# A change to a kernel

A Trainium2 kernel in raw Bass. Each change is traced through the code before it is run; then its result is given, and at the end why.

## The inputs

The reference program's inputs, by name, type and shape:

~~~text
L0_attn_x: float32 [1, 2048, 128]
L0_attn_ln1_w: float32 [128]
L0_attn_mu_r: float32 [128]
L0_attn_mu_k: float32 [128]
L0_attn_mu_v: float32 [128]
L0_attn_mu_w: float32 [128]
L0_attn_mu_g: float32 [128]
L0_attn_Wr: float32 [128, 128]
L0_attn_Wk: float32 [128, 128]
L0_attn_Wv: float32 [128, 128]
L0_attn_Wg: float32 [128, 128]
L0_attn_Wo: float32 [128, 128]
L0_attn_w0: float32 [128]
L0_attn_wA: float32 [128, 64]
L0_attn_wB: float32 [64, 128]
L0_attn_u: float32 [16, 8]
L0_attn_gn_w: float32 [16, 8]
L0_attn_gn_b: float32 [16, 8]
L0_attn_ln2_w: float32 [128]
L0_attn_ffn_w1: float32 [128, 512]
L0_attn_ffn_w2: float32 [512, 128]
L0_ffn_w_switch: float32 [128, 8]
L0_ffn_b_switch: float32 [8]
L0_ffn_w1: float32 [8, 128, 512]
L0_ffn_b1: float32 [8, 512]
L0_ffn_w2: float32 [8, 512, 128]
L0_ffn_b2: float32 [8, 128]
L0_c: float32 [1, 128]
L0_wmod: float32 [128, 768]
L1_attn_in_proj_w: float32 [512, 128]
L1_attn_conv_w: float32 [256, 1, 4]
L1_attn_conv_b: float32 [256]
L1_attn_x_proj_w: float32 [296, 256]
L1_attn_dt_proj_w: float32 [256, 8]
L1_attn_dt_proj_b: float32 [256]
L1_attn_A_log: float32 [256, 16]
L1_attn_D_param: float32 [256]
L1_attn_out_proj_w: float32 [128, 256]
L1_ffn_gate_w: float32 [16, 128]
L1_ffn_expert_bias: float32 [16]
L1_ffn_w_gate: float32 [16, 128, 128]
L1_ffn_w_up: float32 [16, 128, 128]
L1_ffn_w_down: float32 [16, 128, 128]
L1_ffn_shared_gate_w: float32 [128, 128]
L1_ffn_shared_up_w: float32 [128, 128]
L1_ffn_shared_down_w: float32 [128, 128]
L1_c: float32 [1, 128]
L1_wmod: float32 [128, 768]
~~~

## The kernel

This version passes the check below. Parts that the changes do not touch are left out, as marked.

~~~python
import itertools
from contextlib import ExitStack
import concourse.bass as bass
from concourse import mybir
P = 128
T = 2048
N = 512
NCH = T // N
WD_AT = 38600
ARENA_W = WD_AT + 3 * 17 * P
NT = T // P
H, DK = 16, 8
# ... lines 13 to 19 left out
NS = 16
DI = 2
KC = 4
DTR = 8
E1, TOPK = 16, 8
NQ = NCH * NS
TURNS = NCH * (E1 + 1)
LAG = 4
LAST = NCH - 1
# ... lines 29 to 31 left out
def by_turn(*parts):
    table = {}
    for q, name, i in sorted(itertools.chain(*parts), key=lambda item: item[0]):
        table.setdefault(q, []).append((name, i))
    return table
SIDE_AT = {
    "pe": by_turn(chain("pe", [(5, "m_half"), (6, "m_out"), (7, "centre_x"), (8, "centreF"), (9, "varF"), (13, "g_router")]),
                  [(18, "Du0", 1), (19, "Du1", 1), (34, "Du0", 2), (50, "Du0", LAST), (51, "Du1", LAST)],
                  [(62, "g_router", 1), (45, "g_turn", 0), (NQ + 9, "g_turn", 1), (NQ + 15, "g_turn", 2), (NQ + 28, "g_turn", LAST)],
                  [(NQ + 8, "m_half", LAST), (NQ + 8, "m_out", LAST), (NQ + 11, "centreF", LAST), (NQ + 13, "varF", LAST), (NQ + 17, "g_router", LAST)]),
    "act": by_turn(chain("act", [(2, "y_copy"), (6, "gam"), (7, "sqF"), (9, "rsF"), (11, "modF"), (12, "g_act"), (12, "x_hi")]),
                   [(63, "g_act", 1), (46, "turned", 0), (NQ + 10, "turned", 1), (NQ + 16, "turned", 2), (NQ + 29, "turned", LAST)],
                   [(NQ + 11, "sqF", LAST), (NQ + 14, "rsF", LAST), (NQ + 16, "modF", LAST), (NQ + 18, "g_act", LAST), (NQ + 19, "x_hi", LAST)]),
    "dve": by_turn(chain("dve", [(10, "normF")]), [(NQ + 5, "gated", LAST), (NQ + 9, "x_mamba", LAST), (NQ + 15, "normF", LAST)],
                   [(start + k // pace, f"gating{k}", i) for i, (start, pace) in enumerate(((28, 1), (NQ + 1, 4), (NQ + 6, 1), (NQ + 20, 1))) for k in range(4)]),
    "pool": by_turn(chain("pool", [(1, "gated"), (7, "x_mamba"), (12, "x_lo")]), [(NQ + 20, "x_lo", LAST)]),
}
def side_names(name, i):
    if name.startswith("gating"):
        return G_LAST if name[-1] == "0" and i == LAST else G_STEPS[int(name[-1])]
    if name == "g_act" and i < LAST:
        return ["g_act", "g_one"]
    return SIDE_STEPS.get(name, [name])
# ... lines 55 to 62 stand in the diff
RAW_AT = {24 + 4 * k: k + 2 for k in range(WD_PARTS - 2)}
CARRY_TURNS = 2
GATE_PE = {1: [("gate0", 1)], 2: [("gate1", 1)], 3: [("gate0", 2)], 4: [("gate1a", 2)], 5: [("gate1", 2)],
           6: [("gate0a", 3)], 7: [("gate0", 3)], 8: [("gate1a", 3)], 9: [("gate1", 3)],
           10: [("z0", 2)], 11: [("z1", 2)], 12: [("z0", 3)], 13: [("z1", 3)], 14: [("z0", 1)], 15: [("z1", 1)]}
GATE_ACT = {1: ("gate", 0, 1), 2: ("gate", 1, 1), 3: ("gate", 0, 2), 5: ("gate", 1, 2), 7: ("gate", 0, 3), 9: ("gate", 1, 3),
            10: ("z", 0, 2), 11: ("z", 1, 2), 12: ("z", 0, 3), 13: ("z", 1, 3), 14: ("z", 0, 1), 15: ("z", 1, 1)}
STEP_POOL = {4: ("dtg_0", 1), 6: ("dtg_1", 1), 8: ("du_0", 1), 10: ("du_1", 1), 12: ("z0_full", 2), 14: ("z1_full", 2), 15: ("z0_full", 3), 16: ("z1_full", 3),
# ... lines 71 to 77 stand in the diff
       "dt_b0", "dt_b1", "D0", "D1", "cb0", "cb1"] + [f"cw{c}_{j}" for c in range(DI) for j in range(KC)] + \
    [f"A{c}_{n}" for c in range(DI) for n in range(NS)]
CORE = {"centre": P, "mean": P, "eye": P}
CST = {"head_sum": P, "gn_mean": P, "gn_centre": P, "reduce": 2 * 32, "spread": DK * P}
CSTB = {"iota": E0 * CAP, "tri": P, "ones": P, "rank": NT * E0, "seg": NT * E0, "iota_p": E0, "b_switch": NT * E0,
        "w_switch": E0, "b1": E0 * NF, "b2": E0 * P}
WC = {"diag": DI * P, "in": 2 * DI * P, "xp": DI * (DI * P + 3 * 2 * NS + 3 * DTR), "dtp": DI * P, "out": DI * P, "gate": E1, "g_bias": NT // NCH * E1}
BC3 = 3 * 2 * NS
XPW = DI * P + 3 * 2 * NS + 3 * DTR
DT3 = slice(BC3, BC3 + 3 * DTR)
WA = {"Wr": P, "Wk": P, "Wv": P, "Wg": P, "Wo": P, "wA": LORA, "wB": P, "w1": F, "w2": F}
def columns(widths):
    at, out = 0, {}
    for name, w in widths.items():
        out[name] = (at, w)
        at += w
    return out, at
# ... lines 95 to 115 left out
def sequences():
# ... lines 117 to 228 left out
    add(dve, [("kept_x", 0), ("kept_x", 1)], sums(0), places(3), one("xb_zero"), [("kept_x", 2)], sums(1), norm_e(0), [("kept_x", 3)], sums(2), norm_e(1), sums(3), conv(0, 0), norm_e(2), conv(1, 0), norm_e(3),
        conv(0, 1), conv(1, 1), one("dt_w"), conv(0, 2), rest(0), conv(1, 2), conv(0, 3), rest(1), conv(1, 3), one("a_neg", "st_zero"), rest(2), [("bc_hi", LAST), ("bc_r1", LAST), ("dt_hi", LAST), ("dt_parts", LAST)],
# ... lines 231 to 235 left out
    def y_names(q):
        j, y = divmod(q - LAG, NS)
        return ([("Du1", 2)] if (j, y) == (2, 0) else []) + [(f"y{y}_{c}", j) for c in range(DI)]
    for q in range(NQ + TURNS + LAG_E):
        i, n = divmod(q, NS)
        m = q - NQ
        mi, e = divmod(m, E1 + 1)
        if q < NQ:
            decs = [(f"dec{n}_0", i), (f"dec{n}_1", i)]
            act += decs
            if q in MID_AT:
                act.append(("bc_mid", MID_AT[q]))
            pe.append((f"b{n}", i))
            if q < LAG:
                pe += GATE_PE.get(q, [])
            if q == 0:
                pe += [("Du0", 0), ("Du1", 0)]
# ... lines 253 to 261 stand in the diff
            pe.append((f"hd{(m - LAG_E) % (E1 + 1)}", (m - LAG_E) // (E1 + 1)))
        if LAG <= q and q in GATE_PE:
            pe += GATE_PE[q]
        if q < NQ:
            side_add("pe", q)
        if q in GATE_ACT:
            kind, c, j = GATE_ACT[q]
            act += [(f"gate{c}_tanh", j), (f"gate{c}_two", j)] if kind == "gate" else [(f"z{c}_tanh", j), (f"z{c}_half", j), (f"z{c}_one", j)]
        side_add("act", q)
# ... lines 271 to 276 stand in the diff
            act.append((f"h_hi{(m - 1) % (E1 + 1)}", (m - 1) // (E1 + 1)))
        if q + 1 < NQ:
            dve.append((f"dbu{(q + 1) % NS}", (q + 1) // NS))
        if q < NQ:
            dve += [(f"st{n}_0", i), (f"st{n}_1", i)]
            pool += [(f"sc{n}_0", i), (f"sc{n}_1", i)]
            if q in STEP_POOL:
                pool.append(STEP_POOL[q])
            if q in LO_AT:
                pool.append(("bc_lo", LO_AT[q]))
            if n % CARRY_TURNS == CARRY_TURNS - 1:
                pool.append((f"carry{n // CARRY_TURNS}", i))
        side_add("dve", q)
        side_add("pool", q)
        if 0 <= m < TURNS:
            dve += [(f"hh{e}", mi)] + ([(f"hw{e}", mi)] if e < E1 else [])
            pool.append((f"h_lo{e}", mi))
            if mi and e == LAG_E + 1:
                dve.append(("x_out", mi - 1))
    dve.append(("x_out", NCH - 1))
# ... lines 297 to 305 left out
def build(nc, X_in, vec_in, core_in, cst_in, wA_in, wmod_in, cstB_in, wB1_in, wB2_in, wC_in, sel_in, wD_in, out):
# ... lines 307 to 321 left out
    with ctx:
        def sb(name, shape, dt=f32):
            return ctx.enter_context(nc.sbuf_tensor(name, shape, dt))
        def sem(name):
            return ctx.enter_context(nc.semaphore(name))
# ... lines 327 to 336 left out
        c_loaded = [sem(f"c_loaded{k}") for k in range(C_RING)]
        row_loaded = [sem(f"row_loaded{k}") for k in range(W_SLOTS)]
        wd_loaded = [sem(f"wd_loaded{k}") for k in range(WD_PARTS)]
        finished = {e: sem(f"{e}_done") for e in SEQ}
        order = {e: list(steps) for e, steps in SEQ.items()}
        def upto(step, i=0):
            engine, n = count[step, i]
            return finished[engine], n
        def done(step, i=0):
            engine, n = count[step, i]
            assert order[engine].pop(0) == (step, i), (step, i)
            return finished[engine], 1
        def turn(step, q):
            return upto(step.format(q % NS), q // NS)
        def column(step, q):
            return upto(step.format(ORDER[q % DK]), q // DK)
        def expert(step, q):
            return upto(step.format(q % (E1 + 1)), q // (E1 + 1))
        def weighted(q):
            return expert("hw{}" if q % (E1 + 1) < E1 else "hh{}", q)
        X = sb("x", [P, T])
        vec = sb("vec", [P, len(VEC)])
        core = sb("core", [P, core_n])
        mod = sb("mod", [P, 12])
        mtmp = sb("mtmp", [P, 24])
# ... lines 362 to 375 stand in the diff
            return vec[:, k:k + 1]
        def area(at, n):
            return ARENA[:, at:at + n]
        def CORE_(name):
            a, w = core_at[name]
            return core[:, a:a + w]
# ... lines 382 to 393 left out
        wd_flat = over_arena("wD", WD_AT, 3 * (E1 + 1) * P, f32r)
        SV = T + 1
        S = area(0, DK * SV).rearrange("p (v t) -> p v t", v=DK)
        H1 = area(0, T + 1)
        XX = area(1 * 2052, T)
        M0 = area(2 * 2052, T)
        M1 = area(3 * 2052, T)
        at = DK * SV
# ... lines 402 to 429 left out
        HT = over_arena("h_turned", WD_AT, 2 * T, f32r).rearrange("p (s t) -> p s t", s=2)
        OH1 = over_arena("onehot", WD_AT + 2 * T, T, f32r).rearrange("p (s c) -> p s c", s=2)
        YB = over_arena("y", WD_AT, 2 * E0 * P, f32r).rearrange("p (s e m) -> p s e m", s=2, e=E0)
        Y32 = area(33000, 2 * P).rearrange("p (s m) -> p s m", s=2)
        at = DK * SV + 7 * T
        BUF = area(at, E0 * CAP)
        HS = area(at + 1024, 2 * N).rearrange("p (s f t) -> p s f t", s=2, f=NF)
        small = lambda k: area(2780 + k * P, P)
        TOKEN_ROW = [small(k)[0:NT] for k in (7, 8)]
        small3 = lambda k: small(k).rearrange("p (t e) -> p t e", e=E0)
        tiny = lambda k: area(at + 3072 + k * NT, NT)
        ST = area(0, ST_RING * N).rearrange("p (k t) -> p k t", k=ST_RING)
        te_at, xbp_at, wide_at = 8200, 12296, 16400
        assert te_at + 2 * T <= xbp_at and xbp_at + DI * (T + 3) <= wide_at
        TE = area(te_at, T)
        HC = over_arena("layer_in", WD_AT + 2 * T, T, f32)
        tanh_at = [te_at + (2 + c) * N for c in range(DI)] + [WD_AT + E0 * 2 * P + k * N for k in range(4)]
        assert tanh_at[-1] + N <= WD_AT + 2 * T
        ZT = {(c, i): over_arena(f"z_tanh{c}_{i}", tanh_at[2 * (i - 1) + c], N, f32) for i in range(1, NCH) for c in range(DI)}
        XBP = area(xbp_at, DI * (T + 3)).rearrange("p (c t) -> p c t", c=DI)
        at = wide_at
        U, Z, DTG, DU = (area(at + j * DI * T, DI * T).rearrange("p (c t) -> p c t", c=DI) for j in range(4))
        at += 4 * DI * T
# ... lines 453 to 459 stand in the diff
        raw_at = prc_at + PR_RING * N
        assert raw_at + 2 * WD_STEP * P <= wide_at
        PRC = ring(area(prc_at, PR_RING * N), PR_RING)
        WRAW = ring(area(raw_at, 2 * WD_STEP * P), 2)
        R1 = area(place_at[0], T)
        DT_HI, DT_X, DT_WHI, DT_W = (over_arena(name, at_k, n, f32r)[DT3] for name, at_k, n in
                                     (("dt_hi", place_at[0], T), ("dt_x", wide_at + 4 * DI * T + C_RING * N, T), ("dt_w_hi", 2780, DI * P), ("dt_w", WD_AT + 3 * T, DI * P)))
        SPR0 = area(te_at, DI * N).rearrange("p (c t) -> p c t", c=DI)
        def step_size(c, i):
            return SPR0[:, c, :] if i == 0 else ch(DU[:, c, :], i)
# ... lines 470 to 480 stand in the diff
        DIAG = lambda c: WC_("diag")[:, c * P:(c + 1) * P]
        GAM = lambda i: ch(DTG[:, 0, :], i)
        WEIGHT = lambda i: TF[:, i * N + 128:i * N + 192]
# ... lines 484 to 493 stand in the diff
        def scores(i, k):
            return gate_bank(i, 64 * k, 64 * (k + 1))
        def ch(buf, i, off=0):
            return buf[:, i * N + off:(i + 1) * N + off]
        def half(h, i, rows=P):
            return ps[0:rows, (4 * h + i) * N:(4 * h + i + 1) * N]
        def bank(b, lo=0, hi=P):
            return ps[lo:hi, b * N:(b + 1) * N]
        modcol = lambda layer, k: mod[:, 6 * layer + k:6 * layer + k + 1]
        SA, CA, GA, SB_, CB, GB = range(6)
        block = ctx.enter_context(nc.Block())
        def bcast(col2, e):
            return col2.unsqueeze(2).to_broadcast([P, col2.shape[1], e])
# ... lines 507 to 510 left out
        def _(sp):
# ... lines 512 to 520 left out
            sp.dma_start(sel[:], sel_in).then_inc(wc_loaded, 16)
# ... lines 522 to 532 left out
            def keep_c_rows(i):
                sp.wait_ge(*upto("bc_r1", i))
                sp.dma_start(c_rows[i * NS:(i + 1) * NS, :], ch(R1, i)[NS:2 * NS]).then_inc(c_rows_kept, 16)
            def c_row(q):
# ... lines 537 to 539 left out
                if q >= C_RING:
                    sp.wait_ge(*turn("sc{}_1", q - C_RING))
                sp.dma_start(CBR[:, q % C_RING, :], c_rows[q:q + 1, :].partition_broadcast(P)).then_inc(c_loaded[q % C_RING], 16)
            def raw_weights(k):
                if k >= 2:
                    sp.wait_ge(*upto("w_lo", k - 2))
# ... lines 546 to 561 left out
            def weight_row(i, e):
                r = i * E1 + e
                if e == 0:
                    sp.wait_ge(*upto("g_turned", i))
                    sp.dma_start(rows[i * E1:(i + 1) * E1, :], WT[i]).then_inc(rows_kept, 16)
                    sp.wait_ge(rows_kept, 16 * (i + 1))
                if r == 0:
                    sp.wait_ge(*upto("w_lo", WD_PARTS - 1))
                elif r == 3:
                    sp.wait_ge(*upto(f"sc{NS - 1}_1", NCH - 1))
                if r >= W_SLOTS:
                    sp.wait_ge(*upto(f"hw{(r - W_SLOTS) % E1}", (r - W_SLOTS) // E1))
                sp.dma_start(ROW[r % W_SLOTS], rows[i * E1 + e:i * E1 + e + 1, :].partition_broadcast(P)).then_inc(row_loaded[r % W_SLOTS], 16)
# ... lines 575 to 582 left out
        def _(pe):
# ... lines 584 to 625 left out
            def gn_var(i):
                pe.wait_ge(*upto("gn_sq", i))
                pe.wait_ge(*(column("scan{}", (2 * DK - 1) if i == 0 else NR - 1) if i % 2 == 0 else upto("o", LAST - 1 + i // 2)))
# ... lines 629 to 696 left out
            for i in range(NCH + 1):
# ... lines 698 to 705 left out
                if i == 1:
                    pe.wait_ge(*upto("f_x_hi", LAST))
# ... lines 708 to 866 left out
            def y_sum(q):
# ... lines 868 to 870 left out
                for c in range(DI):
                    pe.wait_ge(*upto(f"sc{n}_{c}", i))
                    mm(bank(c + 2 * (i % 2)), CORE_("eye"), PRC[:, (2 * q + c) % PR_RING, :], start=False, stop=(n == NS - 1)).then_inc(*done(f"y{n}_{c}", i))
# ... lines 874 to 884 left out
            def centre_f(i):
# ... lines 886 to 889 left out
                else:
                    pe.wait_ge(*upto("g_turned", 1))
                    pe.wait_ge(*upto("x_mamba", i))
                    mm(b, CORE_("centre"), ch(X, i), start=True, stop=True).then_inc(*done("centreF", i))
            def var_f(i):
                pe.wait_ge(*upto("sqF", i))
                mm(bank(2 * (i % 2)), CORE_("mean"), ch(TF, i), start=True, stop=True).then_inc(*done("varF", i))
# ... lines 897 to 903 left out
            def g_turn(i):
# ... lines 905 to 907 left out
                elif i == 1:
                    pe.wait_ge(*upto("gated_1", LAST))
                elif i == 2:
# ... lines 911 to 920 left out
            def product(out, k, x, wait_lo, start=True, stop=True):
                for wp, xp, last in ((0, 0, False), (1, 0, False), (0, 1, True)):
                    if last and wait_lo:
                        pe.wait_ge(*upto(*wait_lo))
                    r = mm(out, w_parts[wp][:, k, :], x[xp], start=start and (wp, xp) == (0, 0), stop=stop and last)
                return r
            def down(m):
                i, e = divmod(m, E1 + 1)
# ... lines 929 to 948 stand in the diff
            for q in range(NQ):
                i, n = divmod(q, NS)
# ... lines 951 to 958 stand in the diff
                if q == 0:
# ... lines 960 to 974 stand in the diff
                if m < LAG - 1:
                    y_sum(NQ + m + 1 - LAG)
                if m >= LAG_E:
                    down(m - LAG_E)
        @block.scalar
        def _(act):
# ... lines 981 to 988 left out
            def rsqrt_of(k, h, buf, eps, waits, i):
                for w in waits:
                    act.wait_ge(*upto(w, i))
                A(ch(buf, i), half(h, i), ACT.Ln, bias=eps).then_inc(*done(f"ln{k}", i))
                act.wait_ge(*upto(f"ln{k}", i))
                A(ch(buf, i), ch(buf, i), ACT.Exp, scale=-0.5).then_inc(*done(f"rs{k}", i))
            def rsqrt(k, h, buf, eps, waits):
                for i in range(NCH):
                    rsqrt_of(k, h, buf, eps, waits, i)
# ... lines 998 to 1014 left out
            A(spread_r, C("spread"), ACT.Copy).then_inc(*done("spread_r"))
# ... lines 1016 to 1020 left out
            def gn_gates(i):
# ... lines 1022 to 1024 left out
                A(ch(V, i), ch(G, i), ACT.Copy, scale=col("gn_b")).then_inc(*done("gn_b_gate", i))
                act.wait_ge(*upto("gn_b_gate", i))
                A(ch(G, i), ch(G, i), ACT.Copy, scale=col("gn_w")).then_inc(*done("gn_w_gate", i))
            def v_hi(i):
                act.wait_ge(*upto("v_copy", i))
                A(ch(v_parts[:, 0, :], i), ch(V, i), ACT.Copy).then_inc(*done("v_hi", i))
            def r_copy(i):
                act.wait_ge(*upto("r", i))
                A(ch(R, i), half(0, i), ACT.Copy).then_inc(*done("r_copy", i))
# ... lines 1034 to 1046 left out
            for q in range(NR):
                i, v = q // DK, ORDER[q % DK]
                if q % DK == 0:
# ... lines 1050 to 1054 left out
                    A(bank(2 + i % 2), ch(DEC, i), ACT.Copy).then_inc(*done("decay_bank", i))
                if q == 0:
                    nc.scalar.preload_act_table_set("silu_and_others")
                if kv_aside(q):
# ... lines 1059 to 1061 left out
                    A(KVX[:, (q // KV_AHEAD) % 2, :], bank(4 + q % 4), ACT.Copy).then_inc(*done(f"spread_copy{v}", i))
                if 0 <= q - GATE_COLUMN < NCH:
                    act.wait_ge(*upto("g", q - GATE_COLUMN))
                    A(ch(G, q - GATE_COLUMN), bank(0), ACT.Silu).then_inc(*done("g_silu", q - GATE_COLUMN))
# ... lines 1066 to 1101 left out
            def f_hi(f, i):
# ... lines 1103 to 1105 left out
                A(f_parts[0][:, f, :], GEL[:, f, :], ACT.Copy).then_inc(*done(f"f_hi{f}", i))
# ... lines 1107 to 1121 left out
            def h_turned(q):
                act.wait_ge(*upto("h_turn", 4 * q + 3))
                A(ch(HT[:, 0, :], q), half(1, q), ACT.Copy).then_inc(*done("h_turned", q))
# ... lines 1125 to 1131 left out
            A(TOKEN_ROW[0], bank(1, 0, NT)[:, 2 * P:3 * P], ACT.Copy).then_inc(*done("slot_row"))
            act.wait_ge(*upto("scale_turn"))
            A(TOKEN_ROW[1], bank(2, 0, NT)[:, 2 * P:3 * P], ACT.Copy).then_inc(*done("scale_row"))
            act.wait_ge(*upto("dispatch", NT - 1))
            A(BUF[:, 0:N], bank(0), ACT.Copy).then_inc(*done("buf0"))
# ... lines 1137 to 1144 left out
            for e in range(E0):
                act.wait_ge(*upto("y_sum", e))
                A(YB[:, 0, e, :], Y32[:, e % 2, :], ACT.Copy).then_inc(*done("y_hi", e))
# ... lines 1148 to 1152 left out
            def xb_copy(i):
                for c in range(DI):
                    act.wait_ge(*upto(f"xb{c}", i))
                    A(XBP[:, c, i * N + 3:(i + 1) * N + 3], half(1 - c, i), ACT.Copy).then_inc(*done(f"xb{c}_copy", i))
                    A(half(1 - c, i), half(1 - c, i), ACT.Identity, scale=col(f"cw{c}_{KC - 1}"), bias=col(f"cb{c}")).then_inc(*done(f"xb{c}_scaled", i))
# ... lines 1158 to 1161 left out
            A(ABASE[:], vec[:, a0:a0 + DI * NS], ACT.Exp).then_inc(*done("a_exp"))
# ... lines 1163 to 1173 left out
            def proj_out(i):
                act.wait_ge(*upto("bc", i))
                A(ch(BC, i), half(1, i, BC3), ACT.Copy, scale=col("b_rows")[0:BC3]).then_inc(*done("bc_hi", i))
                A(ch(DT_HI, i), half(1, i)[DT3], ACT.Copy, scale=col("x_sign")[DT3]).then_inc(*done("dt_hi", i))
            def u(i):
                for c in range(DI):
                    act.wait_ge(*upto(f"conv{c}_{KC - 2}", i))
                    A(ch(U[:, c, :], i), half(1 - c, i), ACT.Silu).then_inc(*done(f"u{c}", i))
            def z_silu(c):
                act.wait_ge(*upto(f"z{c}", 0))
                A(ch(Z[:, c, :], 0), half(c, 0), ACT.Silu).then_inc(*done(f"z{c}_silu", 0))
            def bc_mid(i):
                act.wait_ge(*upto("bc_r1", i))
                A(ch(BC, i)[0:64], ch(R1, i)[0:64], ACT.Copy).then_inc(*done("bc_mid", i))
            def gate_tanh(c, i):
                act.wait_ge(*upto(f"gate{c}", i))
                A(ch(DTG[:, c, :], i), half(c, 0) if i == 0 else bank(2 + c), ACT.Tanh, scale=0.5).then_inc(*done(f"gate{c}_tanh", i))
                if i:
                    act.wait_ge(*upto(f"gate{c}_tanh", i))
                    A(ch(DTG[:, c, :], i), ch(DTG[:, c, :], i), ACT.Identity, bias=col("two")).then_inc(*done(f"gate{c}_two", i))
# ... lines 1194 to 1197 left out
            def z_parts(c, i):
                act.wait_ge(*upto(f"z{c}", i))
                A(ZT[c, i], bank(2 + c), ACT.Tanh, scale=0.5).then_inc(*done(f"z{c}_tanh", i))
                A(ch(Z[:, c, :], i), bank(2 + c), ACT.Copy, scale=0.5).then_inc(*done(f"z{c}_half", i))
# ... lines 1202 to 1205 left out
            A(DT_WHI, WC_("dtp")[DT3], ACT.Copy, scale=col("w_sign")[DT3]).then_inc(*done("dt_w_hi"))
# ... lines 1207 to 1223 left out
            def sq_f(i):
                act.wait_ge(*upto("centreF", i))
                A(ch(TF, i), bank(2 * (i % 2) + 1), ACT.Square).then_inc(*done("sqF", i))
            def rs_f(i):
# ... lines 1228 to 1230 left out
                A(ch(TF, i), bank(2 * (i % 2)), ACT.Ln, bias=col("eps5")).then_inc(*done("lnF", i))
                act.wait_ge(*upto("lnF", i))
                A(ch(TF, i), ch(TF, i), ACT.Exp, scale=-0.5).then_inc(*done("rsF", i))
                if i == NCH - 1:
                    nc.scalar.preload_act_table_set("silu_and_others")
            def y_copy(i):
                for c in range(DI):
                    act.wait_ge(*upto(f"y{NS - 1}_{c}", i))
                    A(ch(U[:, c, :], i), bank(c + 2 * (i % 2)), ACT.Copy).then_inc(*done(f"y_copy_{c}", i))
            def gam(i):
                act.wait_ge(*upto("m_out", i))
                A(GAM(i), bank(2 * (i % 2)), ACT.Copy, scale=modcol(1, GA)).then_inc(*done("gam", i))
            def mod_f(i):
                act.wait_ge(*upto("normF", i))
                A(ch(HD, i), ch(HD, i), ACT.Identity, scale=modcol(1, CB), bias=modcol(1, SB_)).then_inc(*done("modF", i))
# ... lines 1246 to 1253 left out
            def x_hi(i):
                act.wait_ge(*upto("modF", i))
                A(ch(x_parts[:, 0, :], i), ch(HD, i), ACT.Copy).then_inc(*done("x_hi", i))
            act.wait_ge(*upto("a_neg"))
            def decays(q):
                i, n = divmod(q, NS)
                if q == 0:
                    act.wait_ge(*upto("sp_1", LAST))
                for c in range(DI):
                    if q:
                        act.wait_ge(*turn(f"st{{}}_{c}", q - 1))
                    if n == 0:
                        act.wait_ge(*upto(f"dtg_{c}", i))
                    A(bank(6 + c), ch(DTG[:, c, :], i), ACT.Exp,
                      scale=ABASE[:, c * NS + n:c * NS + n + 1]).then_inc(*done(f"dec{n}_{c}", i))
                if q in MID_AT:
                    bc_mid(MID_AT[q])
            def split(k):
                act.wait_ge(wd_loaded[k], 16)
                if k == 0:
                    act.wait_ge(*upto("bc_lo", LAST))
                A(w_parts[0][:, wd_part(k), :], raw_part(k), ACT.Copy).then_inc(*done("w_hi", k))
            def turned(i):
                act.wait_ge(*upto("g_turn", i))
                if i:
                    act.wait_ge(*upto(f"y{NS - 1}_1", NCH - 1))
                A(WT[i], bank(TURN_BANK[i], 0, E1), ACT.Copy).then_inc(*done("g_turned", i))
            side = {"y_copy": y_copy, "gam": gam, "sqF": sq_f, "rsF": rs_f, "modF": mod_f, "g_act": g_act, "x_hi": x_hi, "turned": turned}
            def side_work(q):
                if q in GATE_ACT:
                    kind, c, i = GATE_ACT[q]
                    (gate_tanh if kind == "gate" else z_parts)(c, i)
                for name, j in SIDE_AT["act"].get(q, ()):
# ... lines 1287 to 1309 stand in the diff
        @block.vector
        def _(dve):
            tt, ts, stt = nc.vector.tensor_tensor, nc.vector.tensor_scalar, nc.vector.scalar_tensor_tensor
            red = nc.vector.tensor_reduce
            dve.wait_ge(*upto("c_exp"))
            ts(mtmp[:, 2:4], mtmp[:, 0:2], 1.0, None, ALU.add).then_inc(*done("c_one"))
# ... lines 1316 to 1318 left out
            tt(mtmp[:, 4:6], mtmp[:, 0:2], vec[:, VEC.index("c0"):VEC.index("c1") + 1], ALU.mult).then_inc(*done("c_silu"))
            def norm_of(k, h, dst, buf, layer, scale, shift, i):
                dve.wait_ge(*upto(f"rs{k}", i))
                tt(ch(dst, i), half(h, i), ch(buf, i), ALU.mult).then_inc(*done(f"norm{k}", i))
                dve.wait_ge(*upto(f"norm{k}", i))
                ts(ch(dst, i), ch(dst, i), modcol(layer, scale), modcol(layer, shift), ALU.mult, ALU.add).then_inc(*done(f"mod{k}", i))
            def norm(k, h, dst, buf, layer, scale, shift):
                for i in range(NCH):
                    norm_of(k, h, dst, buf, layer, scale, shift, i)
            def norm_a(i):
                dve.wait_ge(*upto("rsA", i))
                tt(ch(HLN, i), half(0, i), ch(T1, i), ALU.mult).then_inc(*done("normA", i))
# ... lines 1331 to 1357 left out
            tt(m3[:, :, 2], s3, a3, ALU.mult).then_inc(*done("mod_gate"))
# ... lines 1359 to 1363 left out
            def xx(i):
                dve.wait_ge(*upto("normB", i))
                tt(ch(XX, i), ch(H1, i), ch(H1, i, 1), ALU.subtract).then_inc(*done("xx", i))
# ... lines 1367 to 1386 left out
            def bonus(i):
                dve.wait_ge(*upto("head_ruk", i))
                tt(ch(BONUS, i), bank(1), ch(V, i), ALU.mult).then_inc(*done("bonus", i))
            dve.wait_ge(*upto("mix_g", LAST))
            nc.vector.memset(S[:, :, 0:1], 0.0).then_inc(*done("s_zero"))
            dve.wait_ge(*upto("s_zero"))
            def kv(q):
                i, v = q // DK, ORDER[q % DK]
                dve.wait_ge(*upto(f"spread{v}", i))
                tt(bank(4 + q % 4), bank(4 + q % 4), ch(K, i), ALU.mult).then_inc(*done(f"kv{v}", i))
            def o(i):
                dve.wait_ge(*upto(f"reduce{ORDER[-1]}", i))
                tt(ch(O, i), bank(i % 2), ch(BONUS, i), ALU.add).then_inc(*done("o", i))
# ... lines 1400 to 1424 left out
            def x1(i):
                dve.wait_ge(*upto("wo", i))
                tt(ch(HLN, i), half(1, i), ch(HLN, i), ALU.add).then_inc(*done("x1", i))
# ... lines 1428 to 1448 left out
            def f_lo(f, i):
# ... lines 1450 to 1452 left out
                tt(f_parts[1][:, f, :], GEL[:, f, :], f_parts[0][:, f, :].bitcast(f32), ALU.subtract).then_inc(*done(f"f_lo{f}", i))
            for i in range(NCH + 1):
                if i < NCH:
                    f_lo(1, i)
                if i:
                    b = half(0, i - 1)
                    dve.wait_ge(*upto("down3", i - 1))
                    tt(b, b, ch(HLN, i - 1), ALU.add).then_inc(*done("ffn_sum", i - 1))
# ... lines 1461 to 1479 left out
            step("r_logit", tt, flat(0), ps[:, 0:NT * E0], CB_("b_switch"), ALU.add, waits=[("router",)])
# ... lines 1481 to 1487 left out
            def h_turned_lo(i):
                dve.wait_ge(*upto("h_turned", i))
                tt(ch(HT[:, 1, :], i), half(1, i), ch(HT[:, 0, :], i).bitcast(f32), ALU.subtract).then_inc(*done("h_turned_lo", i))
# ... lines 1491 to 1534 left out
            for e in range(E0):
                for j in range(3):
                    if j == 2:
# ... lines 1538 to 1540 left out
                        tt(Y32[:, e % 2, :], bank(2 + e % 2)[:, 0:P], CB_("b2")[:, e * P:(e + 1) * P], ALU.add).then_inc(*done("y_sum", e))
# ... lines 1542 to 1545 left out
                tt(YB[:, 1, e, :], Y32[:, e % 2, :], YB[:, 0, e, :].bitcast(f32), ALU.subtract).then_inc(*done("y_lo", e))
# ... lines 1547 to 1549 left out
            def moe_sums(i):
                dve.wait_ge(*upto("kept_x", i))
                dve.wait_ge(*upto(f"combine{E0 - 1}", i))
                tt(ch(HB, i), half(0, i), ch(HB, i), ALU.add).then_inc(*done("moe_sum", i))
# ... lines 1554 to 1556 left out
            def norm_e(i):
                dve.wait_ge(*upto("rsE", i))
                tt(ch(HC, i), half(1, i), ch(TE, i), ALU.mult).then_inc(*done("normE", i))
            def bc_r1(i):
                dve.wait_ge(*upto("bc_hi", i))
                tt(ch(R1, i)[0:BC3], half(1, i, BC3), ch(BC, i), ALU.subtract).then_inc(*done("bc_r1", i))
# ... lines 1563 to 1568 left out
            def conv(c, i):
                dve.wait_ge(*upto(f"xb{c}_scaled", i))
                for j in range(KC - 1):
                    if j:
                        dve.wait_ge(*upto(f"conv{c}_{j - 1}", i))
                    stt(half(1 - c, i), XBP[:, c, i * N + j:(i + 1) * N + j], col(f"cw{c}_{j}"), half(1 - c, i),
                        ALU.mult, ALU.add).then_inc(*done(f"conv{c}_{j}", i))
# ... lines 1576 to 1607 left out
            dve.wait_ge(*upto("bc", LAST))
            ts(ch(BC, LAST), half(1, LAST, BC3), col("b_rows")[0:BC3], None, ALU.mult).then_inc(*done("bc_hi", LAST))
            bc_r1(LAST)
            ts(ch(DT_HI, LAST), half(1, LAST)[DT3], col("x_sign")[DT3], None, ALU.mult).then_inc(*done("dt_hi", LAST))
            dt_parts(LAST)
            for c in range(DI):
                dve.wait_ge(*upto(f"sp_{c}", 0))
                stt(ch(DTG[:, c, :], 0), ch(DTG[:, c, :], 0), 2.0, step_size(c, 0), ALU.add, ALU.mult).then_inc(*done(f"dtg_{c}", 0))
            def dbu(q):
                i, n = divmod(q, NS)
                dve.wait_ge(*upto(f"b{n}", i))
                if n == 0:
                    dve.wait_ge(*upto("du_1", i))
# ... lines 1621 to 1627 stand in the diff
                stt(ch(X, i), bank(2 * (i % 2)), modcol(1, GA), ch(X, i), ALU.mult, ALU.add).then_inc(*done("x_mamba", i))
            def norm_f(i):
                dve.wait_ge(*upto("rsF", i))
                tt(ch(HD, i), bank(2 * (i % 2) + 1), ch(TF, i), ALU.mult).then_inc(*done("normF", i))
            def gated(i):
                for c in range(DI):
                    dve.wait_ge(*upto(f"y{NS - 1}_{c}", i))
                    tt(ch(U[:, c, :], i), bank(c + 2 * (i % 2)), ch(Z[:, c, :], i), ALU.mult).then_inc(*done(f"gated_{c}", i))
            dbu(0)
            def states(q):
                i, n = divmod(q, NS)
                for c in range(DI):
                    k = 2 * n + c
                    dve.wait_ge(*upto(f"dec{n}_{c}", i))
                    dve.wait_ge(*upto(f"dbu{n}", i))
                    if q >= ST_RING // DI:
                        dve.wait_ge(*carried(q - ST_RING // DI))
                    nc.vector.tensor_tensor_scan(ST[:, k % ST_RING, :], bank(6 + c), DBU[:, (2 * q + c) % DBU_RING, :], CARRY[:, k:k + 1],
                                                 ALU.mult, ALU.add).then_inc(*done(f"st{n}_{c}", i))
            def carried(q):
                i, n = divmod(q, NS)
                return upto(f"carry{n // CARRY_TURNS}", i)
# ... lines 1650 to 1658 left out
            def gate_top(i):
                dve.wait_ge(*upto("g_score" if i < LAST else "g_half", i))
                tt(SELECT(i), scores(i, 0), WC_("g_bias"), ALU.add).then_inc(*done("g_sel", i))
# ... lines 1662 to 1678 left out
            side = {"normF": norm_f, "gated": gated, "x_mamba": x_mamba,
# ... lines 1680 to 1683 left out
            for q in range(NQ):
                if q + 1 < NQ:
                    dbu(q + 1)
                states(q)
                side_work(q)
            def x_out(i):
                dve.wait_ge(*upto(f"hd{E1}", i))
                dve.wait_ge(*upto("x_mamba", i))
                stt(ch(X, i), bank(hd_bank(i)), modcol(1, GB), ch(X, i), ALU.mult, ALU.add).then_inc(*done("x_out", i))
            for q in range(TURNS):
                i, e = divmod(q, E1 + 1)
                k = q % 2
                side_work(NQ + q)
                dve.wait_ge(*upto(f"silu{e}", i))
# ... lines 1698 to 1710 stand in the diff
        @block.gpsimd
        def _(pool):
            mul = lambda o, a, b: nc.gpsimd.tensor_tensor(o, a, b, ALU.mult)
            nc.gpsimd.memset(H1[:, 0:1], 0.0).then_inc(*done("h1_zero"))
            for i in range(NCH):
                pool.wait_ge(*upto("v_hi", i))
# ... lines 1717 to 1760 left out
            def bc_lo(i):
                pool.wait_ge(*upto("bc_mid", i))
                nc.gpsimd.tensor_tensor(ch(BC, i)[0:32], ch(R1, i)[0:32], ch(BC, i)[0:32], ALU.subtract).then_inc(*done("bc_lo", i))
            def dtg(c, i):
                pool.wait_ge(*upto(f"gate{c}_two", i))
                mul(ch(DTG[:, c, :], i), ch(DTG[:, c, :], i), step_size(c, i)).then_inc(*done(f"dtg_{c}", i))
            def du(c, i):
# ... lines 1768 to 1770 left out
                mul(ch(DU[:, c, :], i), ch(U[:, c, :], i), step_size(c, i)).then_inc(*done(f"du_{c}", i))
# ... lines 1772 to 1781 left out
            def x_mamba(i):
                pool.wait_ge(*upto("centreF", i))
                nc.gpsimd.tensor_tensor(ch(X, i), GAM(i), ch(X, i), ALU.add).then_inc(*done("x_mamba", i))
            def times_c(q):
                i, n = divmod(q, NS)
                for c in range(DI):
                    pool.wait_ge(*upto(f"st{n}_{c}", i))
                    pool.wait_ge(c_loaded[q % C_RING], 16 * (q // C_RING + 1))
                    if q >= LAG:
                        pool.wait_ge(*turn(f"y{{}}_{c}", q - LAG))
                    mul(PRC[:, (2 * q + c) % PR_RING, :], ST[:, (2 * q + c) % ST_RING, :], CBR[:, q % C_RING, :]).then_inc(*done(f"sc{n}_{c}", i))
            def x_lo(i):
                pool.wait_ge(*upto("x_hi", i))
                nc.gpsimd.tensor_tensor(ch(x_parts[:, 1, :], i), ch(HD, i), ch(x_parts[:, 0, :], i).bitcast(f32), ALU.subtract).then_inc(*done("x_lo", i))
            def split(k):
                pool.wait_ge(*upto("w_hi", k))
                nc.gpsimd.tensor_tensor(w_parts[1][:, wd_part(k), :], raw_part(k), w_parts[0][:, wd_part(k), :].bitcast(f32),
                                        ALU.subtract).then_inc(*done("w_lo", k))
            def carry(q):
                i, n = divmod(q, NS)
                k, w = 2 * (n + 1 - CARRY_TURNS), 2 * CARRY_TURNS
                nc.gpsimd.tensor_copy(CARRY[:, k:k + w], ST[:, k % ST_RING:k % ST_RING + w, N - 1]).then_inc(*done(f"carry{n // CARRY_TURNS}", i))
            side = {"gated": gated, "x_mamba": x_mamba, "x_lo": x_lo}
# ... lines 1805 to 1807 left out
            for q in range(NQ):
# ... lines 1809 to 1817 left out
                if q in LO_AT:
                    bc_lo(LO_AT[q])
                if q % CARRY_TURNS == CARRY_TURNS - 1:
                    carry(q)
                side_work(q)
            for q in range(TURNS):
# ... lines 1824 to 1832 stand in the diff
    import numpy as np
    import concourse.bacc as bacc
    from concourse.bass_utils import run_bass_kernel_spmd
    a = {k: np.asarray(v) for k, v in inputs.items()}
    def by_value(w, axis):
        s = w.shape
# ... lines 1839 to 1890 left out
    core = np.concatenate([c[n].astype(np.float32) for n in CORE], 1)
# ... lines 1892 to 1900 left out
    sel = np.zeros((3, 2 * NS, NS, P), np.float32)
    sel[:, np.arange(NS), np.arange(NS)] = 1
    sel = sel.reshape(96, NS, P).astype(bf)
# ... lines 1904 to 1907 left out
    for name, v in arrays.items():
        arrays[name] = v = np.ascontiguousarray(v)
        aps.append(nc.dram_tensor(f"in_{name}", v.shape, mybir.dt.from_np(v.dtype), kind="ExternalInput").ap())
# ... lines 1911 to 1914 left out
~~~

## The check

Each version is built for the chip and then run in the instruction-level simulator with its race detector on. The run must end, and the outputs must be finite and agree with the reference within bounds. A version can fail by a data race, a semaphore race, a deadlock, NaN or inf, wrong values, a read of memory that it has not written, or a refusal by the build. The simulator fills memory that was never written with NaN and refuses most reads of bytes that still belong to an earlier tile.

## Change 1, to the kernel above

~~~diff
--- before.py
+++ after.py
@@ -55,8 +55,9 @@
 TURN_BANK = (2, 3, 1, 1)
 GATE_BANK = (1, 0, 1, 3)
 TAKEN = -2.7182817e38
-LAG_E = 3
-W_SLOTS = 8
+LAG_E = 4
+H_PARTS = LAG_E + 1
+W_SLOTS = 7
 H_RING = 3
 WD_PARTS, WD_STEP = 9, 6
 SPLIT_AT = {18 + 4 * k: k for k in range(WD_PARTS)}
@@ -71,7 +72,14 @@
              17: ("dtg_0", 2), 20: ("dtg_1", 2), 21: ("du_0", 2), 24: ("du_1", 2), 25: ("z0_full", 1), 28: ("z1_full", 1),
              29: ("dtg_0", 3), 32: ("dtg_1", 3), 36: ("du_0", 3), 40: ("du_1", 3)}
 MID_AT, LO_AT = {0: 1, 1: 2, 2: 3}, {3: 1, 5: 2, 7: 3}
-C_RING, DBU_RING, PR_RING, ST_RING = 4, 6, 2 * LAG, 8
+C_RING, DBU_RING, PR_RING, ST_RING = 4, 4, 2 * LAG, 8
+EARLY_AT = {31: 0, 32: 1, 33: 2, 34: 3, 35: 4, 36: 5, 37: 6, 38: 7, 40: 8, 41: 9, 42: 10, 45: 11, 47: 12, 49: 13, 51: 14, 52: 15, 54: 16, 60: 17}
+EARLY = len(EARLY_AT)
+ONE_BANK = 30
+def b_bank(q):
+    return 4 + q % 2 if q < ONE_BANK else 4
+def b_before(q):
+    return next((p for p in range(q - 1, -1, -1) if b_bank(p) == b_bank(q)), None)
 ROUTE_SCALE = 2.826
 VEC = ["ln1_w", "mu_r", "mu_k", "mu_v", "mu_w", "mu_g", "w0", "u", "gn_w", "gn_b", "ln2_w",
        "c0", "c1", "b_rows", "eps5", "eps6", "two", "one", "x_low", "x_sign", "w_low", "w_sign",
@@ -253,9 +261,9 @@
         else:
             side_add("pe", q)
             if 0 < m < TURNS:
-                pe += ([(f"hg{e}", mi)] if m > 1 else []) + [(f"hu{e}", mi)]
+                pe += ([(f"hg{e}", mi)] if m >= EARLY else []) + [(f"hu{e}", mi)]
         if m == 0:
-            pe += [("hg0", 0)] + y_names(q) + [("hg1", 0)] + y_names(q + 1) + [("hu0", 0)]
+            pe += [("hu0", 0)] + y_names(q) + y_names(q + 1)
         elif LAG <= q < NQ + LAG - 1:
             pe += y_names(q + (m > 0))
         if m >= LAG_E:
@@ -271,6 +279,10 @@
         if q in SPLIT_AT:
             act.append(("w_hi", SPLIT_AT[q]))
             pool.append(("w_lo", SPLIT_AT[q]))
+        if q in EARLY_AT:
+            j, early = divmod(EARLY_AT[q], E1 + 1)
+            pe.append((f"hg{early}", j))
+            act.append((f"hg_copy{early}", j))
         if 0 <= m < TURNS:
             act.append((f"silu{e}", mi))
         if 1 <= m <= TURNS:
@@ -362,14 +374,17 @@
         wC = sb("wC", [P, wc_n])
         sel = sb("sel", [96, NS, P], bf16)
         BC = sb("bc", [96, T], bf16)
+        ASIDE = sb("aside", [P, 2 * N])
         CARRY = sb("carry", [P, DI * NS])
         ABASE = sb("abase", [P, DI * NS])
         with nc.sbuf_tensor("arena", [P, WD_AT], f32) as ARENA:
             pass
         def over_arena(name, at, n, dt):
             assert at + n <= ARENA_W, (name, at + n)
-            with nc.sbuf_tensor(f"below_{name}", [P, at], f32), nc.sbuf_tensor(name, [P, n], dt) as t:
-                return t[:]
+            with ExitStack() as below:
+                if at:
+                    below.enter_context(nc.sbuf_tensor(f"below_{name}", [P, at], f32))
+                return below.enter_context(nc.sbuf_tensor(name, [P, n], dt))[:]
         ps = ctx.enter_context(nc.psum_tensor("ps", [P, 8 * N], f32))
         def col(name):
             k = VEC.index(name)
@@ -453,7 +468,6 @@
         ring = lambda buf, s: buf.rearrange("p (s t) -> p s t", s=s)
         CBR = ring(area(at, C_RING * N), C_RING)
         DBU = ring(area(at + C_RING * N, DBU_RING * N), DBU_RING)
-        assert at + (C_RING + DBU_RING) * N <= WD_AT
         WM = 3 * (E1 + 1)
         whi_at = ST_RING * N
         prc_at = whi_at + WM * P
@@ -470,11 +484,22 @@
         HD, TF = Z[:, 0, :], Z[:, 1, :]
         x_parts = over_arena("x_parts", wide_at, 2 * T, f32r).rearrange("p (s t) -> p s t", s=2)
         w_parts = [w.rearrange("p (k m) -> p k m", k=WM) for w in (over_arena("w_hi", whi_at, WM * P, f32r), wd_flat)]
-        at = 16400 + 2 * DI * T
-        HWP = over_arena("h_parts", at, 8 * N, f32r).rearrange("p (s r t) -> p s r t", s=2, r=4)
-        at += DI * T
-        HH, HW, SG = (ring(area(at + k * H_RING * N, n * N), n) for k, n in enumerate((H_RING, H_RING, 2)))
-        assert at + (2 * H_RING + 2) * N <= wide_at + 4 * DI * T
+        at = 16400 + 3 * DI * T
+        rings_at = wide_at + 4 * DI * T
+        tail_at = rings_at + (C_RING + 6) * N
+        assert tail_at + N <= WD_AT
+        chunk_of = lambda buf, c, i: buf[:, c, i * N:(i + 1) * N]
+        slot_at = lambda buf, c, i: wide_at + (2 if buf is DTG else 3) * DI * T + c * T + i * N
+        H_HI = [over_arena(f"h_hi{r}", a, N, f32r) for r, a in enumerate([0, N, 2 * N, 3 * N, slot_at(DU, 1, LAST)])]
+        H_LO = [over_arena(f"h_lo{r}", a, N, f32r) for r, a in enumerate([4 * N, 5 * N, 6 * N, 7 * N, slot_at(DTG, 1, LAST)])]
+        SG = [DBU[:, k, :] for k in range(2)]
+        HW = [DBU[:, 2, :], DBU[:, 3, :], chunk_of(DU, 0, LAST)]
+        assert len(H_HI) == len(H_LO) == H_PARTS and len(HW) == H_RING
+        GATED = [chunk_of(DU, 0, 0), chunk_of(DU, 1, 0), chunk_of(DTG, 1, 0), chunk_of(DTG, 0, 0), chunk_of(DU, 0, 1), chunk_of(DU, 1, 1), chunk_of(DTG, 1, 1),
+                 ASIDE[:, 0:N], ASIDE[:, N:2 * N], HD[:, 0:N], area(rings_at + (C_RING + 4) * N, N), area(rings_at + (C_RING + 5) * N, N),
+                 chunk_of(DTG, 0, 1), TF[:, 0:N], chunk_of(DU, 0, 2), chunk_of(DU, 1, 2), chunk_of(DTG, 1, 2), chunk_of(DTG, 0, 2)]
+        assert len(GATED) == EARLY
+        GAM_SLOT = {3: 0, 12: 1, 17: 2}
         wd_part = lambda k: slice(k * WD_STEP, min((k + 1) * WD_STEP, WM))
         part_of = lambda k: k // WD_STEP
         raw_part = lambda k: WRAW[:, k % 2, 0:(wd_part(k).stop - wd_part(k).start) * P].rearrange("p (k m) -> p k m", m=P)
@@ -484,10 +509,9 @@
         LEFT = lambda i: TF[:, i * N + 192:i * N + 256]
         INVERSE = lambda i: TF[:, i * N + 256:i * N + 260]
         SELECT = lambda i: TF[:, i * N + 320:i * N + 384]
-        rings_at = wide_at + 4 * DI * T
         row_at = [raw_at + k * N for k in range(3)] + [rings_at + k * N for k in range(W_SLOTS - 3)]
         ROW = [area(a, N) for a in row_at]
-        WT = [area(a, N)[0:E1] for a in (rings_at + (C_RING + DBU_RING) * N, prc_at, prc_at + N, prc_at + 2 * N)]
+        WT = [area(a, N)[0:E1] for a in (tail_at, prc_at, prc_at + N, prc_at + 2 * N)]
         hd_bank = lambda i: 2 * (i % 2)
         def gate_bank(i, lo, hi):
             return bank(GATE_BANK[i])[:, lo:hi]
@@ -929,20 +953,24 @@
                 if e == 0:
                     pe.wait_ge(*(upto("x_out", i - 2) if i >= 2 else upto("lnF", LAST) if i else upto("g_w", 1)))
                 pe.wait_ge(*upto(f"h_hi{e}", i))
-                product(bank(hd_bank(i)), 3 * e + 2, [HWP[:, p, m % 4, :] for p in range(2)], (f"h_lo{e}", i),
+                product(bank(hd_bank(i)), 3 * e + 2, [H_HI[m % H_PARTS], H_LO[m % H_PARTS]], (f"h_lo{e}", i),
                         start=(e == 0), stop=(e == E1)).then_inc(*done(f"hd{e}", i))
             def gate_product(m):
                 i, e = divmod(m, E1 + 1)
                 pe.wait_ge(*upto("x_lo", i))
-                if i == 0:
-                    pe.wait_ge(*upto("w_lo", part_of(3 * e + 2)))
-                if m < 2:
-                    pe.wait_ge(*turn("dbu{}", NQ - 2 + m))
+                if m < EARLY:
+                    pe.wait_ge(*upto("w_lo", part_of(3 * e)))
+                if m < EARLY:
+                    pe.wait_ge(*(expert("hg_copy{}", m - 1) if m else turn("dbu{}", ONE_BANK - 1)))
+                elif m < EARLY + 2:
+                    pe.wait_ge(*(expert("hg_copy{}", EARLY - 1) if m % 2 else turn("dbu{}", NQ - 1)))
                 else:
                     pe.wait_ge(*expert("silu{}", m - 2))
-                product(bank(4 + m % 2), 3 * e, [ch(x_parts[:, p, :], i) for p in range(2)], None).then_inc(*done(f"hg{e}", i))
+                product(bank(4 + m % 2 if m >= EARLY else 5), 3 * e, [ch(x_parts[:, p, :], i) for p in range(2)], None).then_inc(*done(f"hg{e}", i))
             def up_product(m):
                 i, e = divmod(m, E1 + 1)
+                if m == 0:
+                    pe.wait_ge(*upto("w_lo", WD_PARTS - 1))
                 pe.wait_ge(*(weighted(m - 2) if m >= 2 else upto(f"st{NS - 1}_{m}", NCH - 1)))
                 product(bank(6 + m % 2), 3 * e + 1, [ch(x_parts[:, p, :], i) for p in range(2)], None).then_inc(*done(f"hu{e}", i))
             pe.wait_ge(*upto("sp_1", 1))
@@ -951,8 +979,8 @@
                 if n == 0:
                     pe.wait_ge(*upto("bc_lo", i))
                 if q >= 2:
-                    pe.wait_ge(*turn("dbu{}", q - 2))
-                mm(bank(4 + q % 2), sel[:, n, :], BC[:, i * N:(i + 1) * N], start=True, stop=True).then_inc(*done(f"b{n}", i))
+                    pe.wait_ge(*turn("dbu{}", b_before(q)))
+                mm(bank(b_bank(q)), sel[:, n, :], BC[:, i * N:(i + 1) * N], start=True, stop=True).then_inc(*done(f"b{n}", i))
                 if q >= LAG:
                     y_sum(q - LAG)
                 gates(q)
@@ -960,15 +988,15 @@
                     d_u(0, 0)
                     d_u(1, 0)
                 side_work(q)
+                if q in EARLY_AT:
+                    gate_product(EARLY_AT[q])
             side_work(NQ)
-            gate_product(0)
+            up_product(0)
             y_sum(NQ - LAG)
-            gate_product(1)
             y_sum(NQ - LAG + 1)
-            up_product(0)
             for m in range(1, TURNS + LAG_E):
                 side_work(NQ + m)
-                if 1 < m < TURNS:
+                if EARLY <= m < TURNS:
                     gate_product(m)
                 if m < TURNS:
                     up_product(m)
@@ -1287,23 +1315,37 @@
                     side[name](j)
                 if q in SPLIT_AT:
                     split(SPLIT_AT[q])
+            def gate_copy(m):
+                i, e = divmod(m, E1 + 1)
+                act.wait_ge(*upto(f"hg{e}", i))
+                if m in GAM_SLOT:
+                    act.wait_ge(*upto("x_mamba", GAM_SLOT[m]))
+                A(GATED[m], bank(5), ACT.Copy).then_inc(*done(f"hg_copy{e}", i))
             for q in range(NQ):
                 decays(q)
                 side_work(q)
+                if q in EARLY_AT:
+                    gate_copy(EARLY_AT[q])
             nc.scalar.preload_act_table_set("silu_and_others")
             def h_hi(q):
                 i, e = divmod(q, E1 + 1)
                 act.wait_ge(*upto(f"hw{e}" if e < E1 else f"hh{e}", i))
-                if q >= 4:
-                    act.wait_ge(*expert("hd{}", q - 4))
-                A(HWP[:, 0, q % 4, :], (HW if e < E1 else HH)[:, q % H_RING, :], ACT.Copy).then_inc(*done(f"h_hi{e}", i))
+                if q >= H_PARTS:
+                    act.wait_ge(*expert("hd{}", q - H_PARTS))
+                elif q < 4:
+                    act.wait_ge(*upto(f"sc{NS - ST_RING // DI + q // 2}_{q % 2}", LAST))
+                A(H_HI[q % H_PARTS], HW[q % H_RING], ACT.Copy).then_inc(*done(f"h_hi{e}", i))
             for q in range(TURNS):
                 i, e = divmod(q, E1 + 1)
                 side_work(NQ + q)
-                act.wait_ge(*upto(f"hg{e}", i))
-                if q >= 2:
-                    act.wait_ge(*expert("hh{}", q - 2))
-                A(SG[:, q % 2, :], bank(4 + q % 2), ACT.Silu).then_inc(*done(f"silu{e}", i))
+                if q < EARLY:
+                    act.wait_ge(*upto(f"hg_copy{e}", i))
+                    A(GATED[q], GATED[q], ACT.Silu).then_inc(*done(f"silu{e}", i))
+                else:
+                    act.wait_ge(*upto(f"hg{e}", i))
+                    if q >= EARLY + 2:
+                        act.wait_ge(*expert("hh{}", q - 2))
+                    A(SG[q % 2], bank(4 + q % 2), ACT.Silu).then_inc(*done(f"silu{e}", i))
                 if q:
                     h_hi(q - 1)
             h_hi(TURNS - 1)
@@ -1621,7 +1663,7 @@
                 if q >= DBU_RING // DI:
                     dve.wait_ge(*turn("st{}_1", q - DBU_RING // DI))
                 a = (DI * q) % DBU_RING
-                tt(DBU[:, a:a + DI, :], bank(4 + q % 2).unsqueeze(1).to_broadcast([P, DI, N]), DU[:, :, i * N:(i + 1) * N],
+                tt(DBU[:, a:a + DI, :], bank(b_bank(q)).unsqueeze(1).to_broadcast([P, DI, N]), DU[:, :, i * N:(i + 1) * N],
                    ALU.mult).then_inc(*done(f"dbu{n}", i))
             def x_mamba(i):
                 dve.wait_ge(*upto("m_out", i))
@@ -1698,13 +1740,12 @@
                 dve.wait_ge(*upto(f"hu{e}", i))
                 if q >= H_RING:
                     dve.wait_ge(*expert("h_lo{}", q - H_RING))
-                h = q % H_RING
-                tt(bank(6 + k) if e < E1 else HH[:, h, :], bank(6 + k), SG[:, k, :], ALU.mult).then_inc(*done(f"hh{e}", i))
+                tt(bank(6 + k) if e < E1 else HW[q % H_RING], bank(6 + k), GATED[q] if q < EARLY else SG[k], ALU.mult).then_inc(*done(f"hh{e}", i))
                 if e < E1:
                     dve.wait_ge(*upto(f"hh{e}", i))
                     r = i * E1 + e
                     dve.wait_ge(row_loaded[r % W_SLOTS], 16 * (r // W_SLOTS + 1))
-                    tt(HW[:, h, :], bank(6 + k), ROW[r % W_SLOTS], ALU.mult).then_inc(*done(f"hw{e}", i))
+                    tt(HW[q % H_RING], bank(6 + k), ROW[r % W_SLOTS], ALU.mult).then_inc(*done(f"hw{e}", i))
                 if i and e == LAG_E + 1:
                     x_out(i - 1)
             x_out(NCH - 1)
@@ -1824,9 +1865,9 @@
                 i, e = divmod(q, E1 + 1)
                 side_work(NQ + q)
                 pool.wait_ge(*upto(f"h_hi{e}", i))
-                if q >= 4:
-                    pool.wait_ge(*expert("hd{}", q - 4))
-                nc.gpsimd.tensor_tensor(HWP[:, 1, q % 4, :], (HW if e < E1 else HH)[:, q % H_RING, :], HWP[:, 0, q % 4, :].bitcast(f32),
+                if q >= H_PARTS:
+                    pool.wait_ge(*expert("hd{}", q - H_PARTS))
+                nc.gpsimd.tensor_tensor(H_LO[q % H_PARTS], HW[q % H_RING], H_HI[q % H_PARTS].bitcast(f32),
                                         ALU.subtract).then_inc(*done(f"h_lo{e}", i))
         assert not any(order.values()), {k: v[:3] for k, v in order.items()}
 def kernel(**inputs):
~~~

### Trace

1. The diff, hunk by hunk.
   - Constants: `LAG_E` 3 to 4, `H_PARTS` 5, `W_SLOTS` 8 to 7.
   - `DBU_RING` 6 to 4. `EARLY_AT` gives 18 gate products a turn inside the scan; `b_bank` and `b_before` put the b products from q=30 on in bank 4.
   - `sequences()`: early `hg`, `hg_copy` steps, and `hu0` ahead of the last y sums.
   - `ASIDE` (4 KiB a partition); `over_arena` accepts `at` 0.
   - `HWP`, `HH` and the old `HW`, `SG` go; `H_HI`, `H_LO`, `SG`, `HW`, `GATED` lie over ST, DBU, DU, DTG, Z and `ASIDE`.
   - `ROW`, `WT` addresses; PE products; ACT `gate_copy`, `h_hi`, silu; DVE `dbu`, hh/hw; Pool `h_lo`.

2. Do the step lists match the code? PE at q<64: side, then `hg`, as `side_work(q)` then `gate_product`. At m=0: side, `hu0`, y60, y61; the code calls `up_product(0)`, `y_sum(60)`, `y_sum(61)`. At m=1,2 y62, y63 follow `hu`. ACT: dec, gate and side, `w_hi`, `hg_copy`; the code agrees. `x_out` at e=5 follows hh/hw in both. No assertion fires.

3. Do b and dbu keep their banks? q=28 uses bank 4, 29 bank 5, 30 bank 4 with `b_before(30)`=28, q=31 waits dbu30, q=63 waits dbu62. `gate_product(0)` waits dbu29, the last reader of bank 5; later early products wait `hg_copy(m-1)`. `hg18` (bank 4) waits dbu63, `hg19` (bank 5) waits `hg_copy` of 17. The banks are closed.

4. Can the tighter b31 wait lock the engines? dbu30 stands in DVE trip 29, behind gating0 at trip 28, which needs the chunk-0 router. The offsets in `chain` are left out (lines 29 to 31); the early turns at 31 to 54 need `x_lo(0)`, an earlier step of that chain. Parts: m=0 needs part 0 (split at q=18), m=8 at q=40 needs part 4 (q=34), m=16 at q=54 needs part 8 (q=50). `hg_copy` on ACT waits only for PE's same turn, whose b needs dbu(q-1). The printed lines show no cycle.

5. DBU with four slots: dbu(q) writes 2q%4 and the next, after `st` of q-2. q=2 reuses slots 0,1 after st0; q=63 uses 2,3 after st61. The wait `q >= DBU_RING // DI` follows the new size.

6. `GATED`: is each place free?
   - m=0, q=31, DU0 chunk 0: last read by dbu15; `hg0` waited dbu29.
   - m=3, m=12, m=17 in DTG0: GAM is read by Pool `x_mamba`, and `GAM_SLOT` waits for chunks 0, 1, 2.
   - m=6, q=37, DTG1 chunk 1: last read by dec31_1; ACT waited st31_1 at decays(32).
   - m=13, q=49, TF chunk 0: ACT `turned(0)` at q=46 waited `g_turn(0)`.
   - m=14, q=51, DU0 chunk 2: dbu47 is past.
   - m=10, 11 are old DBU slots 4 and 5, outside the ring of four.
   Each silu runs in place after its `hg_copy` wait. ACT writes SBUF from PSUM bank 5, a legal route.

7. `ROW`: three raw slots and CBR slots 0 to 3; `r == 3` waits `sc15_1` of the last chunk, so CBR is no longer read. `HW[0]` and `HW[1]` are DBU 2 and 3, read by st63_0 and st63_1; hh0 follows `hu0`, which waits `st15_0`, and `hu1` waits `st15_1`. `HW[2]` is DU0 LAST, last read by dbu63 on DVE before st63. These are closed.

8. Ring depth in the tail: h_hi(5) waits hd0, issued by PE at m=4 after `hu4`, so it is reachable. hw(3) waits h_lo(0). x_out(0) at DVE turn 22 waits hd16, issued by PE at m=20. No cycle there.

9. Space: the arena is 45128 × 4 = 180512 bytes. X 8192, BC 4096, sel 4096, `ASIDE` 4096, wC 2112 columns at most 8448, core 1536, and a few hundred for the rest: about 211.7 kB against the about 208 KiB that the Trainium skill's SBUF page calls usable. Part of the declarations is left out, so this is close but shows no overflow.

10. `H_HI` 0 to 3 and `H_LO` 0 to 3 now lie over ST slots 0 to 7 (`area(0, ST_RING * N)`). Who reads those last? st at q=60 fills slots 0,1; q=61 slots 2,3; q=62 slots 4,5; q=63 slots 6,7. Two Pool readers exist. One is `times_c`. The other is `carry`: `ST[:, k % ST_RING:k % ST_RING + w, N - 1]`, run at every odd q<64 without excluding the last chunk. At q=61: n=13, k=24, w=4, so it reads slots 0 to 3 at column 511, and increments `carry6`.

11. What does ACT wait for before `h_hi(0)` writes `H_HI[0]`, columns 0 to 511 of slot 0? `upto(sc12_0, LAST)`, which is q=60 on Pool; `hw0`; its own earlier steps. The carry at q=61 follows `sc12_0` on Pool, so that wait does not cover it. h_hi(1) waits `sc12_1`, h_hi(2) `sc13_0`, h_hi(3) `sc13_1`; all come before `carry6` in Pool's order.

12. Does another path bring `carry6` of the last chunk? `states(63)` waits `carried(59)`: n=11, `carry5`. Nothing later waits a carry. hw0 needs silu0, hu0, row 0. hu0 waits `st15_0` and `w_lo` 8 (Pool q=50), and PE before it did only `y_sum(59)`, since `hu0` now precedes y60 and y61. Row 0 waits `w_lo` 8 and `g_turned` 0; the `sc15_1` wait starts at r=3. c_row(63) waits only sc59_1. ACT's decays(63) waits st62, hence carry5. ACT's printed side steps at NQ and NQ+1 are empty, and `gated` LAST on DVE comes at NQ+5, after hw0. No path reaches Pool past `sc12_0`.

13. Do the addresses truly meet? `over_arena("h_hi0", 0, ...)` enters no `below` tensor, so it begins at the arena's base, where ST begins. Column 511 of slot 0 is the last word of the 512 that h_hi(0) writes. So an ACT write and a Pool read of the same bytes stand unordered. The Trainium skill's overview says that engines run in parallel and synchronize only through semaphores.

14. `H_LO` 0 to 3 over slots 4 to 7 are written by Pool itself, behind carry7 in its own stream on the same partitions; `H_HI[4]` and `H_LO[4]` follow the last dbu and decays through hw4. These leave the `carry6` read as the gap.

15. Weighing: no deadlock or builder refusal is shown. The forecast is a data race between `carry` at q=61 and `h_hi` of the first turns over ST slots 0 to 3. In time the carry may well run first, but no wait says so, and a detector that follows semaphores should report it.

Verdict before the run: it fails with a data race (chance of passing: 14 in 100).

### Result

The version failed with a data race.

~~~text
RaceCondition: Single-core race (core 0)
WRITE(h_hi0) without proper synchronization with prior op READ(arena) which is Pool instruction #272, but this WRITE is only synchronized with Pool instructions through #267.
Prior Instruction I-7051 :  PL TensorCopy out=[dt.float32@carry_set+24:[[32, 128], [1, 4]]] in=[dt.float32@arena_set+511:[[38600, 128], [512, 4]]]  update:S[pool_done]++1
Current Instruction I-3890 : ACT Activation wait:S[pool_done]>=262 out=[dt.float32r@h_hi0_set:[[512, 128], [1, 512]]] in=[dt.float32@arena_set+35856:[[38600, 128], [1, 512]], 0, 1, 0] func=ActivationFunctionType.Copy  update:S[act_done]++1
~~~

## Trying a fix

Steps 10 to 13 found this: Pool #272 is `carry6`, input `arena_set+511`, output `carry_set+24`; ACT I-3890 writes `h_hi0`, ordered only through Pool #267. The repair must make `h_hi` wait for `carry6` of `LAST`, which follows `sc12` and `sc13` in Pool's queue.

~~~diff
--- before.py
+++ after.py
@@ -1334,5 +1334,5 @@
                     act.wait_ge(*expert("hd{}", q - H_PARTS))
                 elif q < 4:
-                    act.wait_ge(*upto(f"sc{NS - ST_RING // DI + q // 2}_{q % 2}", LAST))
+                    act.wait_ge(*upto(f"carry{(NS - ST_RING // DI + q // 2) // CARRY_TURNS}", LAST))
                 A(H_HI[q % H_PARTS], HW[q % H_RING], ACT.Copy).then_inc(*done(f"h_hi{e}", i))
             for q in range(TURNS):
~~~

For q 0 to 3 the index is (12 + q // 2) // 2 = 6, so each copy waits for `carry6`, the last reader of slots 0 to 3, and thereby for all four products. Pool reaches it with y sums through 57, which PE issues inside the scan, so no cycle appears. No count or space changes. A second race over the reused DU, DTG or TF places could still show, since the first may have hidden it; the printed waits make that less likely. Chance of passing: 85 in 100.

The patched version failed with a data race.

~~~text
RaceCondition: Single-core race (core 0)
WRITE(h_lo0) without proper synchronization with prior op READ(arena) which is Pool instruction #273, but this WRITE is only synchronized with Pool instructions through #272.
Prior Instruction I-7055 :  PL TensorTensor wait:S[pe_done]>=522 out=[dt.float32@arena_set+12672:[[38600, 128], [1, 512]]] in=[dt.float32@arena_set+2048:[[38600, 128], [1, 512]], dt.float32@arena_set+33808:[[38600, 128], [1, 512]]] op=AluOpType.mult  update:S[pool_done]++1
Current Instruction I-7070 :  PL TensorTensor wait:S[act_done]>=454 out=[dt.float32r@h_lo0_set:[[512, 128], [1, 512]]] in=[dt.float32@arena_set+35856:[[38600, 128], [1, 512]], dt.float32@h_hi0_set:[[512, 128], [1, 512]]] op=AluOpType.subtract  update:S[pool_done]++1
~~~

### A second try, on top of the first

The first race is gone: the message now names `h_lo0`, a fault that the first one hid. Step 14 let Pool's queue order cover it, but the detector asks for a wait. Pool #273, prior I-7055, reads `arena_set+2048`, which is 4 * 512, ST slot 4: `sc14_0` of `LAST`. I-7070 writes `h_lo0` at the same place after waiting only for ACT, whose `carry6` wait brings Pool through #272. `H_LO` 1 to 3 lie over slots 5 to 7, read by `sc14_1`, `sc15_0` and `sc15_1`; `carry7` reads all four. The repair must order these writes after `carry7`. Waiting for it in `h_hi` also keeps `carry6` ordered, since `carry7` follows it, and `h_lo` already waits for `h_hi`.

~~~diff
--- before.py
+++ after.py
@@ -1334,5 +1334,5 @@
                     act.wait_ge(*expert("hd{}", q - H_PARTS))
                 elif q < 4:
-                    act.wait_ge(*upto(f"carry{(NS - ST_RING // DI + q // 2) // CARRY_TURNS}", LAST))
+                    act.wait_ge(*upto(f"carry{NS // CARRY_TURNS - 1}", LAST))
                 A(H_HI[q % H_PARTS], HW[q % H_RING], ACT.Copy).then_inc(*done(f"h_hi{e}", i))
             for q in range(TURNS):
~~~

The name becomes `carry7`, the last step that reads ST. ACT waits for it before `h_hi` 0 to 3, and each `h_lo` inherits it through `h_hi`, so both hazards close. Pool reaches `carry7` with y sums through 59, which PE issues by q=63, before the tail, so no cycle appears. Space and step counts stay. The remaining risk is a further hidden race over DU, DTG or the row slots later in the tail. Chance of passing: 84 in 100.

The patched version passed the check.

The run confirms that waiting for `carry7` satisfies the detector on both orders; the patched version was not run on a chip. It adds more order than needed: `h_hi` 0 to 3 write slots 0 to 3, for which `carry6` was enough, so `h_hi(0)` and `h_hi(1)` can no longer overlap Pool's q=62 and q=63 work. The narrower place for `carry7` is a Pool wait before `h_lo0`, beside `carry6` in `h_hi`.

## Why change 1 failed

The rule, from the detector's two messages, is that a write by ACT or Pool of a new buffer laid over a ring needs a wait or an explicit drain that covers the last earlier read of its bytes. A wait for an earlier step of the reader's engine does not reach that far. The run of the first try adds that the detector asks for this also when reader and writer are both on Pool: between the two it takes no credit from Pool's queue order.

That second order is another matter than the first. The Trainium skill's GPSIMD page says that each Q7 core works on its own 16 partitions and starts an instruction when it has finished its share of the one before. `sc14_0` and `h_lo0` both cover the 128 partitions from partition 0, so the same core reads and later writes each byte. For that pair the added wait only answers the check (inferred, not run on a chip).

Before the change `HWP` lay over the DTG area, so no tail write fell on ST and the last carries needed no guard.

On a chip the first order was equally open, but the raced read only feeds CARRY columns 24 to 27 after the last chunk's scans n=12 and n=13 used them. The printed code reads those columns nowhere later, so by those lines that race would change no output (not run).

The trace in hindsight. The forecast of a data race was right. Steps 11 and 12 decided it: `sc12_0` does not cover the later `carry6`, and no other path does.

Step 14 is false where it leaves the `carry6` read as the gap. It trusted Pool's own stream for `H_LO` 0 to 3, and the second run refused exactly that, at the product `sc14_0`, which comes even before the `carry7` that the step names.

Step 4 is false in "waits only for PE's same turn": `gate_copy` also waits for `x_mamba` at m=3, 12 and 17, as step 6 itself says. Its conclusion holds, since the patched version ran to the end without a deadlock.

Step 15 is false where it spreads the `carry6` race over all of slots 0 to 3. `hu2` follows y62 in PE's order, and y62 waits for `sc14_1`, so `h_hi(2)` was already ordered after `carry6` through `hw2`. Row 3 waits for `sc15_1`, which orders `h_hi(3)` through `hw3`. Only `h_hi(0)` and `h_hi(1)` were open against that carry.

Step 12's "c_row(63) waits only sc59_1" rests on left-out lines, as does step 4's chain. Step 9's close sum is settled: the build went through. The trace did not see that `carry6` of the last chunk writes values that no printed line reads afterwards.

To carry over. When a new buffer is laid over a ring, list every reader of the ring's slots, strided copies of one column included, and check that a wait, direct or through other steps, reaches the last of them on each engine. Do so also on the final chunk where its result is unused, and, for this detector, also when reader and writer are both on Pool.
